# A change to a kernel

A Trainium2 kernel in raw Bass. Each change is traced through the code before it is run; then its result is given, and at the end why.

## The inputs

The reference program's inputs, by name, type and shape:

~~~text
x: float32 [8, 256, 256]
ctx_512: float32 [8, 64, 64]
L0_xattn_Wq: float32 [2048, 256]
L0_xattn_w_kc_q: float32 [16, 128, 192]
L0_xattn_w_kc_kv: float32 [16, 128, 64]
L0_xattn_W_qr: float32 [16, 192, 64]
L0_xattn_W_kr: float32 [16, 64, 64]
L0_xattn_Wo: float32 [256, 2048]
L0_ffn_w_gate_up: float32 [2048, 256]
L0_ffn_w_proj: float32 [256, 1024]
L1_xattn_Wq: float32 [2048, 256]
L1_xattn_w_kc_q: float32 [16, 128, 192]
L1_xattn_w_kc_kv: float32 [16, 128, 64]
L1_xattn_W_qr: float32 [16, 192, 64]
L1_xattn_W_kr: float32 [16, 64, 64]
L1_xattn_Wo: float32 [256, 2048]
L1_ffn_gate_w: float32 [8, 256]
L1_ffn_w1: float32 [8, 256, 176]
L1_ffn_w3: float32 [8, 256, 176]
L1_ffn_w2: float32 [8, 176, 256]
L1_ffn_sw1: float32 [256, 352]
L1_ffn_sw3: float32 [256, 352]
L1_ffn_sw2: float32 [352, 256]
L2_xattn_Wq: float32 [256, 256]
L2_xattn_Wkv_expand: float32 [512, 64]
L2_xattn_Wout: float32 [256, 256]
L2_ffn_Wg: float32 [704, 256]
L2_ffn_Wu: float32 [704, 256]
L2_ffn_Wd: float32 [256, 704]
L2_ffn_Wr: float32 [8, 256]
L2_ffn_Ag: float32 [8, 16, 256]
L2_ffn_Bg: float32 [8, 704, 16]
L2_ffn_Au: float32 [8, 16, 256]
L2_ffn_Bu: float32 [8, 704, 16]
L2_ffn_Ad: float32 [8, 16, 704]
L2_ffn_Bd: float32 [8, 256, 16]
L3_xattn_Wq: float32 [256, 256]
L3_xattn_Wkv_expand: float32 [512, 64]
L3_xattn_Wout: float32 [256, 256]
L3_ffn_gate_w: float32 [256, 8]
L3_ffn_gate_b: float32 [8]
L3_ffn_w1: float32 [8, 256, 1024]
L3_ffn_b1: float32 [8, 1024]
L3_ffn_w2: float32 [8, 1024, 256]
L3_ffn_b2: float32 [8, 256]
~~~

## The kernel

This version passes the check below. Parts that the changes do not touch are left out, as marked.

~~~python
from contextlib import ExitStack
import concourse.bass as bass
from concourse import mybir
F32 = mybir.dt.float32
BF16 = mybir.dt.bfloat16
F32R = mybir.dt.float32r
ALU = mybir.AluOpType
ACT = mybir.ActivationFunctionType
AX = mybir.AxisListType
LAYERS = 8
P = 128
NB = 8
SQ = 256
D = 256
KC = D // P
NT = NB * SQ // P
L = 64
# ... lines 18 to 21 left out
CQ = 192
# ... lines 23 to 25 left out
E = 8
TB = 512
NBLK = NB * SQ // TB
TPB = TB // P
CHOICES = 2
NG = CHOICES * NT + E - 1
EW = 32
I32, U32 = mybir.dt.int32, mybir.dt.uint32
# ... lines 34 to 39 left out
def pairs_of_steps(eng, first, step, last, count=NB):
# ... lines 41 to 54 left out
        def link(ins):
            done[0] += 1
            ins.then_inc(self.chain, 1)
            dve.wait_ge(self.chain, done[0])
# ... lines 59 to 74 left out
class Attention0:
    RAW = 3
    def __init__(self, c, ctx, arena):
# ... lines 78 to 80 left out
        ps = lambda n, s: ctx.enter_context(c.nc.psum_tensor(f"a0_{n}", s, F32))
# ... lines 82 to 84 left out
    def fold(self, d, ternary):
        nc, c, RAW = self.nc, self.c, self.RAW
        with ExitStack() as ctx:
# ... lines 88 to 98 left out
            with nc.Block() as block:
# ... lines 100 to 197 left out
                def _(act):
                    def z_copy(n):
                        act.wait_ge(z_ready, n + 1)
                        nc.scalar.activation(Z[:], PZ[0:HALF, 0:4 * C], ACT.Copy).then_inc(z_copied, 1)
                    def y_copy(n):
                        act.wait_ge(y_ready, n + 1)
                        nc.scalar.activation(Y, PY[:, 0:2 * C], ACT.Copy).then_inc(y_copied, 1)
                    def f_copy(n):
# ... lines 206 to 208 left out
                        nc.scalar.activation(NP[:, n % 2, :], PF[:, 0:3 * D], ACT.Copy).then_inc(f_copied, 1)
# ... lines 210 to 227 left out
                def _(dve):
# ... lines 229 to 235 left out
                    beside = (lambda: ternary.find_scale(dve, 0), lambda: ternary.round(dve, 0),
# ... lines 237 to 251 left out
    def run(self, ternary):
        nc, c = self.nc, self.c
        with ExitStack() as ctx:
# ... lines 255 to 257 left out
            S = self.arena[:, 0:2048].rearrange("p (t n) -> p t n", t=2)
            PT = self.arena[:, 2048:4096].rearrange("p (j s) -> p j s", j=NPAIR)
# ... lines 260 to 266 left out
            with nc.Block() as block:
# ... lines 268 to 329 left out
                def _(act):
# ... lines 331 to 336 left out
                    def exponential(b, t):
                        act.wait_ge(shifted, 2 * b + t + 1)
                        nc.scalar.activation(S[:, t, :], S[:, t, :], ACT.Exp).then_inc(exped, 1)
# ... lines 340 to 360 left out
                def _(dve):
                    def normalize(b):
                        if b >= 2:
                            dve.wait_ge(x_filled, b - 1)
                        for t in range(2):
                            n = 2 * b + t
                            nc.vector.tensor_scalar(xn[:, b % 2, t, :], c.X[:, n, :], c.mean[:, n:n + 1],
                                                    c.rstd[:, n:n + 1], ALU.subtract, ALU.mult).then_inc(normed, 1)
                    def shift(b, t):
                        n, src = 2 * b + t, heads(self.SC[:, t])
                        dve.wait_ge(scored, n + 1)
                        nc.vector.tensor_reduce(mx[:, t, :], src, AX.X, ALU.max).then_inc(maxed, 1)
# ... lines 373 to 375 left out
                        nc.vector.tensor_tensor(heads(S[:, t]), src, wide(mx[:, t]), ALU.subtract).then_inc(shifted, 1)
                    def invert(b, t):
                        n = 2 * b + t
                        dve.wait_ge(exped, n + 1)
                        nc.vector.tensor_reduce(sm[:, t, :], heads(S[:, t]), AX.X, ALU.add).then_inc(summed, 1)
# ... lines 381 to 424 left out
class EarlyWeights:
    RING = 3
    def __init__(self, c, ctx):
        n, self.c = self.RING * 1536, c
        self.arena = ctx.enter_context(c.nc.sbuf_tensor("arena", [P, n + NPAIR * (2 * HALF + C)], F32))
# ... lines 430 to 437 left out
class Attention1:
# ... lines 439 to 441 left out
    def __init__(self, c, ctx):
        self.c, self.nc = c, c.nc
        sb = lambda n, s: ctx.enter_context(c.nc.sbuf_tensor(f"a1_{n}", s, F32))
        ps = lambda n, s: ctx.enter_context(c.nc.psum_tensor(f"a1_{n}", s, F32))
# ... lines 446 to 451 left out
    def fold(self, d, early):
        nc, c, RAW = self.nc, self.c, early.RING
        with ExitStack() as ctx:
# ... lines 455 to 463 left out
            with nc.Block() as block:
# ... lines 465 to 562 left out
                def _(act):
                    norm.scalar(act)
                    for n in range(NPAIR):
                        for k in range(KC):
                            src = self.STG[:, k, 0:2 * CQ].rearrange("p (i n) -> p i n", i=2)
# ... lines 568 to 573 left out
                            nc.scalar.activation(out4[:, :, n % 2], src[:, :, 128:192].rearrange(
                                "p i (a q) -> p i a q", a=2), ACT.Copy).then_inc(m_copied, 1)
# ... lines 576 to 578 left out
                        nc.scalar.activation(NP[:, n % 2, :], self.TR[:, n % 2, :], ACT.Copy).then_inc(f_copied, 1)
# ... lines 580 to 585 left out
    def run(self, arena):
        nc, c, NCH = self.nc, self.c, self.NCH
        with ExitStack() as ctx:
# ... lines 589 to 592 left out
            QP, S, PT = (arena[:, i * 2048:(i + 1) * 2048] for i in range(3))
            QP, PT = (a.rearrange("p (j s) -> p j s", j=NPAIR) for a in (QP, PT))
            S = S.rearrange("p (t n) -> p t n", t=2)
# ... lines 596 to 604 left out
            with nc.Block() as block:
                @block.tensor
                def _(pe):
# ... lines 608 to 632 left out
                    def fold_rows(b, g):
# ... lines 634 to 637 left out
                        for j in (4 * g, 4 * g + 2):
                            for ab in range(2):
                                for i in range(2):
                                    for o in range(2):
                                        r, at = slice(64 * i, 64 * i + 64), (i + o) % 2 * C
                                        nc.tensor.matmul(out(j + o)[at:at + C], self.G[r, j + o, ab, :],
                                                         QR[r, j + o, ab, :], start=(j == 4 * g and ab == 0), stop=False,
                                                         skip_group_check=True)
                        for m in (2 * g, 2 * g + 1):
                            for ab in range(2):
                                for quarter in range(4):
                                    r, o, i = slice(32 * quarter, 32 * quarter + 32), quarter % 2, quarter // 2
                                    at = (i + o) % 2 * C
                                    ins = nc.tensor.matmul(out(2 * m + o)[at:at + C], self.G[r, NPAIR + m, ab, :],
                                                           QR[r, NPAIR + m, ab, :], start=False, stop=(ab == 1),
                                                           skip_group_check=True)
# ... lines 654 to 700 left out
                def _(act):
# ... lines 702 to 712 left out
                    def exponential(b, t):
                        act.wait_ge(shifted, 2 * b + t + 1)
                        nc.scalar.activation(S[:, t, :], S[:, t, :], ACT.Exp).then_inc(exped, 1)
# ... lines 716 to 737 left out
                def _(dve):
                    def normalize(b):
                        if b >= 2:
                            dve.wait_ge(x_filled, b - 1)
                        for t in range(2):
                            n = 2 * b + t
                            nc.vector.tensor_scalar(xn[:, b % 2, t, :], c.X[:, n, :], c.mean[:, n:n + 1],
                                                    c.rstd[:, n:n + 1], ALU.subtract, ALU.mult).then_inc(normed, 1)
# ... lines 746 to 760 left out
                    def shift(b, t):
                        n, src = 2 * b + t, heads(self.SC[:, t])
                        dve.wait_ge(scored, n + 1)
                        nc.vector.tensor_reduce(mx[:, t, :], src, AX.X, ALU.max).then_inc(maxed, 1)
# ... lines 765 to 767 left out
                        nc.vector.tensor_tensor(heads(S[:, t]), src, wide(mx[:, t]), ALU.subtract).then_inc(shifted, 1)
                    def invert(b, t):
                        n = 2 * b + t
                        dve.wait_ge(exped, n + 1)
                        nc.vector.tensor_reduce(sm[:, t, :], heads(S[:, t]), AX.X, ALU.add).then_inc(summed, 1)
# ... lines 773 to 807 left out
class HeadAttention:
    SCALE = 0.25
    def __init__(self, c, ctx, name, loaded, later=None):
# ... lines 811 to 813 left out
        sb = lambda n, s, d=F32: ctx.enter_context(nc.sbuf_tensor(f"{name}_{n}", s, d))
        ps = lambda n, s: ctx.enter_context(nc.psum_tensor(f"{name}_{n}", s, F32))
        sem = lambda n: c.sem(f"{name}_{n}")
# ... lines 817 to 825 left out
        self.S = sb("S", [P, 2, 2, H * L])
# ... lines 827 to 952 left out
    def act(self, act, norm):
        nc = self.nc
        def place_keys(g):
            act.wait_ge(self.w_loaded, self.loaded)
            act.wait_ge(self.k_ready, 1)
            src = self.SC[:, g, :].rearrange("p (b l) -> p b l", b=NB)
# ... lines 959 to 1014 left out
    def dve(self, dve, norm):
        nc, c = self.nc, self.c
        v = nc.vector
        def normalize(b, p):
            if b >= 2:
                dve.wait_ge(self.x_filled, b - 1)
            for t in range(2):
                v.tensor_scalar(self.xn[:, p, t, :], c.X[:, 2 * b + t, :], c.mean[:, 2 * b + t:2 * b + t + 1],
                                c.rstd[:, 2 * b + t:2 * b + t + 1], ALU.subtract, ALU.mult).then_inc(self.normed, 1)
# ... lines 1024 to 1031 left out
        def greatest(b, p, t):
            mx = self.mx[:, p, t, :].rearrange("p (r a) -> p r a", r=4)
            dve.wait_ge(self.scored, b + 1)
            v.tensor_reduce(mx, self.scores_of(t), AX.X, ALU.max).then_inc(self.maxed, 1)
        def shift(b, p, t):
            src, out = self.scores_of(t), self.shifted_of(p, t)
# ... lines 1038 to 1060 left out
        v.tensor_copy(self.ctx2[:].rearrange("p b (a l) -> p b a l", a=2),
                      c.ctxT[:, :, None, :].to_broadcast([P, NB, 2, L])).then_inc(self.masks_ready, 1)
        v.tensor_copy(self.idb[:], c.ident[:]).then_inc(self.masks_ready, 1)
        v.tensor_copy(self.maskb[:], c.causal[:, None, :].to_broadcast([P, 4, L])).then_inc(self.masks_ready, 1)
# ... lines 1065 to 1094 left out
    def run(self, norm):
        nc = self.nc
        with nc.sbuf_tensor(f"{self.name}_ctx2", [P, NB, 2 * L], F32) as self.ctx2, nc.Block() as block:
# ... lines 1098 to 1103 left out
def transpose_x(c, name, XT, rows=None, logits=None, loads=None, first_loads=None, keep=None):
# ... lines 1105 to 1108 left out
    with ExitStack() as ctx:
# ... lines 1110 to 1116 left out
        with nc.Block() as block:
            @block.vector
            def _(dve):
                norm.vector(dve)
                for t in range(NT):
                    nc.vector.tensor_scalar(xn[:, t, :], c.X[:, t, :], c.mean[:, t:t + 1], c.rstd[:, t:t + 1],
                                            ALU.subtract, ALU.mult).then_inc(normed, 1)
# ... lines 1124 to 1170 left out
            def _(act):
                norm.scalar(act)
                for b in range(NB):
                    act.wait_ge(filled, b + 1)
                    nc.scalar.activation(XT[:, :, b * SQ:(b + 1) * SQ],
                                         PX[:, b % 2, :].rearrange("p (k s) -> p k s", k=KC), ACT.Copy).then_inc(copied, 1)
                if logits:
                    act.wait_ge(quarters_ready, 1)
                    nc.scalar.activation(LT[:], PQ[:], ACT.Copy).then_inc(quarters_copied, 1)
def gated(c, ctx, name, XT, W1, W3, W2, n_ch, rms=False, on_pool=None, loads=None):
    nc = c.nc
    sb = lambda n, s, t=F32: ctx.enter_context(nc.sbuf_tensor(f"{name}_{n}", s, t))
    ps = lambda n, s: ctx.enter_context(nc.psum_tensor(f"{name}_{n}", s, F32))
# ... lines 1184 to 1188 left out
    if rms:
        HH, HL = sb("hidden_high", [P, 2, TB], F32R), sb("hidden_low", [P, 2, TB], F32R)
        SQH, SQA, ones = sb("squares", [P, 2, TB]), sb("square_sum", [P, TB]), sb("ones", [P, 2])
        PS = ps("sum_squares", [P, TPB])
# ... lines 1193 to 1199 left out
    with nc.Block() as block:
# ... lines 1201 to 1253 left out
        def _(act):
            if rms:
                act.wait_ge(ones_set, 2)
            with act.Fori(0, NBLK) as b:
                for ch in range(n_ch):
# ... lines 1259 to 1263 left out
                    if rms:
# ... lines 1265 to 1267 left out
                        nc.scalar.activation(HH[:, p, :], HS[:, p, :], ACT.Copy).then_inc(hh_done, 1)
# ... lines 1269 to 1273 left out
        def _(dve):
            if rms:
                nc.vector.memset(ones[:], 1.0).then_inc(ones_set, 1)
# ... lines 1277 to 1337 left out
class Ternary:
    NG = (2 * 1024 * D + D * 1024) // P // 64
# ... lines 1340 to 1348 left out
        sb = lambda n, s, t: ctx.enter_context(self.c.nc.sbuf_tensor(f"f0_{n}", s, t))
        N = self.N
        self.raw, self.m = self.c.head_w[:].rearrange("p (a g n) -> p a g n", a=2, n=64), sb("below", [P, N, 64], BF16)
# ... lines 1352 to 1360 left out
    def link(self, dve, ins):
        self.done += 1
        ins.then_inc(self.chain, 1)
        dve.wait_ge(self.chain, self.done)
# ... lines 1365 to 1368 left out
        link = lambda ins: self.link(dve, ins)
# ... lines 1370 to 1379 left out
    def round(self, dve, i):
        v, w, p = self.c.nc.vector, self.part(i), i % 2
        wide = lambda a: a[:, :, None].to_broadcast([P, self.N, 64])
        link = lambda ins: self.link(dve, ins)
        link(v.tensor_tensor(self.m[:], w, wide(self.gn), ALU.is_lt))
        link(v.tensor_tensor(self.r[:, p], w, wide(self.g), ALU.is_gt))
        v.tensor_tensor(self.r[:, p], self.r[:, p], self.m[:], ALU.subtract).then_inc(self.rounded, 1)
        dve.wait_ge(self.rounded, i + 1)
    def scale(self, pool, i):
# ... lines 1389 to 1393 left out
        g.tensor_tensor(r, r, w, ALU.subtract).then_inc(self.scaled, 1)
        pool.wait_ge(self.scaled, 3 * i + 2)
        g.tensor_tensor(w, w, r, ALU.add).then_inc(self.scaled, 1)
def turn_high_low(c, ternary, XH, XL, WGU, WP):
# ... lines 1398 to 1401 left out
    with ExitStack() as ctx:
# ... lines 1403 to 1405 left out
        PW = ctx.enter_context(nc.psum_tensor("f0_pw", [P, 2, 1024], BF16))
        in_turns = lambda weights, tokens: [weights(0), weights(1), tokens(0), tokens(1)] + [
            part(i) for i in range(2, 6) for part in (weights, tokens)] + [tokens(6), tokens(7)]
        with nc.Block() as block:
            @block.vector
            def _(dve):
                def normalize(b):
                    for t in range(2 * b, 2 * b + 2):
                        nc.vector.tensor_scalar(xn[:, t, :], c.X[:, t, :], c.mean[:, t:t + 1], c.rstd[:, t:t + 1],
                                                ALU.subtract, ALU.mult).then_inc(normed, 1)
                def low_part(b):
                    dve.wait_ge(x_copied, b + 1)
                    cols = slice(b * SQ, (b + 1) * SQ)
                    nc.vector.tensor_tensor(XL[:, :, cols], PX[:, b % RX, :].rearrange("p (k s) -> p k s", k=KC),
                                            XH[:, :, cols].bitcast(F32), ALU.subtract).then_inc(x_split, 1)
# ... lines 1421 to 1453 left out
            def _(act):
                def weights(f):
                    act.wait_ge(w_filled, f + 1)
                    if f < 4:
                        out, src = WGU[:, :, 512 * f:512 * (f + 1)], PW[:, f % 2, :].rearrange("p (k n) -> p k n", k=KC)
                    else:
                        out, src = WP[:, 4 * (f - 4):4 * (f - 3), :], PW[:, f % 2, :].rearrange("p (j n) -> p j n", j=4)
                    nc.scalar.activation(out, src, ACT.Copy).then_inc(w_copied, 1)
# ... lines 1462 to 1469 left out
def ternary_ffn(c, ternary, loads):
    nc = c.nc
    F = F0
    with ExitStack() as ctx:
        sb = lambda n, s, t: ctx.enter_context(nc.sbuf_tensor(f"f0_{n}", s, t))
        XH, XL = sb("x_high", [P, KC, NB * SQ], F32R), sb("x_low", [P, KC, NB * SQ], F32R)
        WGU = sb("wgu", [P, KC, 2 * F], F32R)
        WP = sb("wp", [P, F // P, D], F32R)
# ... lines 1478 to 1481 left out
class Router:
    def __init__(self, c, ctx, name, PL, renorm, bias=None, into=None):
        nc = c.nc
        sb = lambda n, s: ctx.enter_context(nc.sbuf_tensor(f"{name}_{n}", s, F32))
        self.c, self.PL, self.renorm, self.bias = c, PL, renorm, bias
        self.comb = into if into is not None else sb("comb", [P, NT, 4 * E])
        self.S3 = [P, NT, E]
        self.Pr, self.t0, self.second, self.first = (sb(n, self.S3) for n in ("probs", "rest", "second_at", "first_at"))
# ... lines 1490 to 1494 left out
    def link(self, dve, ins):
        self.done += 1
        ins.then_inc(self.chain, 1)
        dve.wait_ge(self.chain, self.done)
    def wide(self, a):
        return a[:, :, None].to_broadcast(self.S3)
    def pick(self, dve):
        v, Pr, m, r, wide = self.c.nc.vector, self.Pr, self.m, self.r, self.wide
        link = lambda ins: self.link(dve, ins)
        order = self.c.order[:, None, :].to_broadcast(self.S3)
        src = self.PL
        by_block = lambda a: a.rearrange("p (q i) e -> p q i e", q=NBLK)
        if self.bias is not None:
            link(v.tensor_tensor(by_block(Pr[:]), src,
                                 self.bias[:, None, None, :].to_broadcast([P, NBLK, TPB, E]), ALU.add))
            src = by_block(Pr[:])
# ... lines 1511 to 1527 left out
        for slot, where in enumerate((self.first, self.second)):
            v.tensor_copy(self.comb[:, :, slot * E:(slot + 1) * E], where[:]).then_inc(self.picked, 1)
        dve.wait_ge(self.picked, CHOICES)
    def weigh(self, dve):
        v, Pr, t0, m, r = self.c.nc.vector, self.Pr, self.t0, self.m, self.r
        link = lambda ins: self.link(dve, ins)
# ... lines 1534 to 1542 left out
        dve.wait_ge(self.combined, CHOICES)
# ... lines 1544 to 1547 left out
class SharedExpert:
    def __init__(self, c, ctx, name, XT, W1, W3, W2, n_ch, blocks, out, psum=None, loaded=None):
# ... lines 1550 to 1552 left out
        sb = lambda n, s: ctx.enter_context(c.nc.sbuf_tensor(f"{name}_{n}", s, F32))
        ps = lambda n, s: ctx.enter_context(c.nc.psum_tensor(f"{name}_{n}", s, F32))
# ... lines 1555 to 1559 left out
        sem = lambda n: c.sem(f"{name}_{n}")
# ... lines 1561 to 1584 left out
    def half_act(self, act, n):
# ... lines 1586 to 1591 left out
        self.nc.scalar.activation(self.UP[:, p, :], self.PU[:, p, :], ACT.Copy).then_inc(self.up_copied, 1)
    def rows_act(self, act, i):
        act.wait_ge(self.down_done, self.n_ch * (i + 1))
        b = self.blocks[i]
        self.nc.scalar.activation(self.out[:, b], self.PY, ACT.Copy).then_inc(self.y_copied, 1)
# ... lines 1597 to 1637 left out
def moe_gated_ffn(c, d):
    nc = c.nc
    n_ch, I, WX = 3, 176, 2 * 176
    with ExitStack() as ctx:
        sb = lambda n, s: ctx.enter_context(nc.sbuf_tensor(f"f1_{n}", s, F32))
        sem = lambda n: c.sem(f"f1_{n}")
        XT = sb("xT", [P, KC, NB * SQ])
# ... lines 1645 to 1647 left out
        YS = nc.dram_tensor("f1_results", ((CHOICES * NT + NG) * P, D), F32, kind="Internal").ap()
# ... lines 1649 to 1661 left out
        with nc.psum_tensor("f1_logits", [P, TPB, NBLK, EW], F32) as PL:
# ... lines 1663 to 1670 left out
        with ExitStack() as m:
            mb = lambda n, s: m.enter_context(nc.sbuf_tensor(f"f1_{n}", s, F32))
            ps = lambda n: m.enter_context(nc.psum_tensor(f"f1_{n}", [P, 2, 512], F32))
# ... lines 1674 to 1676 left out
            PX, PH, PT, PY = ps("rows_p"), ps("up_e"), ps("hidden_p"), ps("down_e")
# ... lines 1678 to 1687 left out
            with nc.Block(no_gpsimd_drain=True) as block:
# ... lines 1689 to 1719 left out
                def _(pe):
# ... lines 1721 to 1752 left out
                    def first():
# ... lines 1754 to 1769 left out
                    pe.wait_ge(xt_copied, NG)
                    pe.wait_ge(h_done, NG)
                    pe.wait_ge(ht_copied, NG)
# ... lines 1773 to 1775 left out
                def _(act):
                    def copy(g, p):
                        act.wait_ge(x_read, g + 1)
                        nc.scalar.activation(XGT[:, p, :], PX[:, p, 0:D], ACT.Copy).then_inc(xt_copied, 1)
# ... lines 1780 to 1784 left out
                    def copy_hidden(g, p):
                        act.wait_ge(ht_filled, g + 1)
                        nc.scalar.activation(HT[:, p, :], PT[:, p, 0:D], ACT.Copy).then_inc(ht_copied, 1)
                    def first():
# ... lines 1789 to 1806 left out
                def _(dve):
# ... lines 1808 to 1819 left out
                    def first():
# ... lines 1821 to 1828 left out
                    for q in range(NBLK):
                        dve.wait_ge(back[q], 16 * CHOICES)
# ... lines 1831 to 1847 left out
class LowRank:
# ... lines 1849 to 1853 left out
        sb = lambda n, s: ctx.enter_context(c.nc.sbuf_tensor(f"f2_{n}", s, F32))
        sem = lambda n: c.sem(f"f2_{n}")
# ... lines 1856 to 1859 left out
        self.comb, self.logits = sb("comb", [P, NT, 4 * E]), sb("logits_kept", [P, NT, E])
# ... lines 1861 to 1865 left out
    def work(self, ctx):
        sb = lambda n, s: ctx.enter_context(self.nc.sbuf_tensor(f"f2_{n}", s, F32))
        ps = lambda n, s: ctx.enter_context(self.nc.psum_tensor(f"f2_{n}", s, F32))
        sem = lambda n: self.c.sem(f"f2_{n}")
        self.router = Router(self.c, ctx, "f2", self.logits[:].rearrange("p (q i) e -> p q i e", q=NBLK),
                             renorm=False, into=self.comb)
# ... lines 1872 to 1888 left out
    def bank(self, b, ch, e=None):
# ... lines 1890 to 1896 left out
    def products(self, out, w, at, rhs, ch, first, last):
        if ch < self.CH - 1:
            return self.nc.tensor.matmul(out, w[:, at:at + P], rhs, start=first, stop=last)
        for h in range(2):
            ins = self.nc.tensor.matmul(out[h * 64:h * 64 + 64, 0:TB // 2], w[:, at:at + 64],
                                        rhs[:, h * (TB // 2):(h + 1) * (TB // 2)], start=first, stop=last)
        return ins
    def pe(self, pe):
        nc, CH = self.nc, self.CH
        def base(b, ch):
# ... lines 1907 to 1919 left out
        def turn_comb():
            pe.wait_ge(self.router.picked, CHOICES)
            pe.wait_ge(self.router.combined, CHOICES)
            for b in range(NBLK):
                ins = nc.tensor.transpose(self.PA[:, 0, b * P:(b + 1) * P],
                                          self.comb[:, TPB * b:TPB * (b + 1), :].rearrange("p t n -> p (t n)"),
# ... lines 1926 to 1940 left out
        def expert_down(n, e):
# ... lines 1942 to 1945 left out
            if ch < CH - 1:
                ins = nc.tensor.matmul(self.PA[:, e, :], self.AD[:, ch, :], self.HE[:, e, :], start=(ch == 0), stop=False,
                                       skip_group_check=True)
            else:
                for h in range(2):
                    half = slice(h * (TB // 2), (h + 1) * (TB // 2))
                    ins = nc.tensor.matmul(self.PA[:, e, half], self.AD[:, ch + h, :], self.HE[:, e, 0:TB // 2],
                                           start=False, stop=True, skip_group_check=True)
            ins.then_inc(self.ea_done, 1)
        def base_down(b, ch):
# ... lines 1956 to 1960 left out
            if ch < CH - 1:
                for t in range(TPB):
                    ins = nc.tensor.matmul(self.PY[:, t, :], h[:, t * P:(t + 1) * P], self.WD[:, ch, :],
                                           start=(ch == 0 and t % 2 == 0), stop=False, skip_group_check=True)
            else:
                for t in range(2):
                    for half in range(2):
                        rows = slice(64 * half, 64 * half + 64)
                        ins = nc.tensor.matmul(self.PY[:, 2 * half + t, :], h[rows, t * P:(t + 1) * P],
                                               self.WD[rows, ch, :], start=False, stop=False, skip_group_check=True)
            ins.then_inc(self.based, 1)
        def out_rank(b):
            pe.wait_ge(self.ta_summed, b + 1)
            for t in range(TPB):
                ins = nc.tensor.matmul(self.PY[:, t, :], self.TA[:, 0, t * P:(t + 1) * P], self.BD2[:], start=False,
                                       stop=True, skip_group_check=True)
            ins.then_inc(self.y_ready, 1)
        pe.wait_ge(self.loaded, 16 * 8)
        base(0, 0)
        base(0, 1)
        pe.wait_ge(self.bu_copied, 1)
        base(0, 2)
# ... lines 1983 to 1991 left out
        base(0, 3)
# ... lines 1993 to 1999 left out
        base(0, 4)
# ... lines 2001 to 2006 left out
        base(0, 5)
        pe.wait_ge(self.low_copied, 8)
        masks(3)
        for b in range(NBLK):
            for ch in range(CH):
                n = CH * b + ch
                if b + 1 < NBLK:
# ... lines 2014 to 2017 left out
                    base(b + 1, ch)
# ... lines 2019 to 2045 left out
    def act(self, act):
        nc, CH = self.nc, self.CH
        def base_copies(b, ch):
# ... lines 2049 to 2053 left out
            nc.scalar.activation(self.BG[:, at, 0:w], self.PG[:, s, 0:w], ACT.Copy).then_inc(self.bg_copied, 1)
# ... lines 2055 to 2057 left out
            nc.scalar.activation(self.BU[:, at, 0:w], self.PU[:, s, 0:w], ACT.Copy).then_inc(self.bu_copied, 1)
        def low_copies(b):
# ... lines 2060 to 2062 left out
            for i, out in ((0, self.PG), (1, self.PU)):
                act.wait_ge(self.low_ready, 2 * b + i + 1)
                nc.scalar.activation(self.LOW[:, b % 2, i, :], out[:, s, :], ACT.Copy, scale=2.0
                                     ).then_inc(self.low_copied, 1)
        def weight_copies(b):
            act.wait_ge(self.w_ready, b + 1)
            for r, bank in enumerate(self.mask_banks(b)):
                at = (TPB * b + r) * P
                act.wait_ge(self.low_masked, TPB * b + r + 1)
                nc.scalar.activation(self.WM[:, :, at:at + P], bank[:, 2 * P:4 * P].rearrange("p (e s) -> p e s", e=2),
                                     ACT.Copy, scale=2.0).then_inc(self.w_copied, 1)
        self.router.exponential(act)
# ... lines 2075 to 2080 left out
        nc.scalar.activation(self.CT[:], self.PA[:, 0, :], ACT.Copy).then_inc(self.ct_copied, 1)
# ... lines 2082 to 2101 left out
    def dve(self, dve):
        nc, c, CH = self.nc, self.c, self.CH
        v = nc.vector
        def mask(b):
            dve.wait_ge(self.w_ready, b + 1)
            dve.wait_ge(self.low_copied, 2 * b + 2)
            for r, bank in enumerate(self.mask_banks(b)):
                at = (TPB * b + r) * P
                S = [P, 2, 2, P]
                v.tensor_tensor(self.TM[:, :, :, at:at + P],
                                self.LOW[:, b % 2, None, :, r * P:(r + 1) * P].to_broadcast(S),
                                bank[:, 0:2 * P].rearrange("p (e s) -> p e s", e=2)[:, :, None, :].to_broadcast(S),
# ... lines 2114 to 2143 left out
        self.router.pick(dve)
        self.router.weigh(dve)
# ... lines 2146 to 2167 left out
        for ch in range(CH):
# ... lines 2169 to 2174 left out
                for e in range(2):
                    n = 2 * (CH * b + ch) + e
                    pool.wait_ge(self.es_done, n + 1)
                    pool.wait_ge(self.eu_done, n + 1)
                    if n >= 2:
                        pool.wait_ge(self.ea_done, n - 1)
                    nc.gpsimd.tensor_tensor(self.HE[:, e, 0:w], self.SG[:, e, 0:w], self.UU[:, e, 0:w], ALU.mult
                                            ).then_inc(self.eh_done, 1)
    def run(self):
        with self.nc.Block() as block:
            block.tensor(self.pe)
            block.scalar(self.act)
            block.vector(self.dve)
            block.gpsimd(self.pool)
            @block.sync
            def _(sp):
                sp.dma_start(self.c.head_w[:], self.d["a3_w"]).then_inc(self.c.head_loaded, 16)
def lora_ffn(c, d):
    with ExitStack() as ctx:
        low_rank = LowRank(c, ctx, d)
        with c.nc.psum_tensor("f2_logits", [P, TPB, NBLK, EW], F32) as PL:
            transpose_x(c, "f2", low_rank.XT, logits=(c.gate2, PL), loads=low_rank.load, keep=low_rank.logits)
        low_rank.work(ctx)
        low_rank.run()
def dispatch(c, ctx, name, make_router, loads=None, make_beside=None, first_rows=None, list_at=None, weigh_later=False,
             first_weights=None):
    nc = c.nc
    NC2 = CHOICES * NT
    keep = lambda n, s, t: ctx.enter_context(nc.sbuf_tensor(f"{name}_{n}", s, t))
    token_at, result_at = keep("token_at", [P, NG], U32), keep("result_at", [P, NG], U32)
    place_of = keep("place_of", [P, NC2], U32)
    expert_of, weight = keep("expert_of", [P, NG], I32), keep("weight", [P, NC2], F32)
    with ExitStack() as tmp:
        router = make_router(ctx if weigh_later else tmp)
        beside = make_beside(tmp) if make_beside else None
        comb = router.comb
        sb = lambda n, s: tmp.enter_context(nc.sbuf_tensor(f"{name}_{n}", s, F32))
        const = c.sort_const
        at = [0]
        def part(n):
# ... lines 2215 to 2236 stand in the diff
        taken_ready, ranked, spread_ready, listed = (c.sem(f"{name}_{n}") for n in (
            "taken_ready", "ranked", "spread_ready", "listed"))
        tile_known, lane_known = c.sem(f"{name}_tile_known"), c.sem(f"{name}_lane_known")
        id_ready, n_parts = c.sem(f"{name}_id_ready"), 4
        def weigh(dve):
            router.weigh(dve)
            for ch in range(CHOICES):
                ins = nc.vector.tensor_reduce(weight[:, ch * NT:(ch + 1) * NT], comb[:, :, (2 + ch) * E:(3 + ch) * E],
                                              AX.X, ALU.add)
            return ins
        with nc.Block(no_gpsimd_drain=True) as block:
            if loads:
                block.sync(loads)
            @block.gpsimd
            def _(pool):
                if beside:
                    beside.pool_first(pool)
                pool.wait_ge(tile_known, 1)
                for ch in range(CHOICES):
                    half = slice(ch * NT, (ch + 1) * NT)
                    nc.gpsimd.tensor_tensor(id_parts[:, half, 0, :], in_tile[:, half, :],
                                            ids[:, half, None].to_broadcast([P, NT, NG]), ALU.mult
                                            ).then_inc(id_ready, 1)
                if beside:
                    beside.pool(pool)
                if first_rows:
                    pool.wait_ge(tokens_known, 1)
# ... lines 2264 to 2269 stand in the diff
                act.wait_ge(tile_known, 1)
                nc.scalar.activation(id_parts[:, :, 1, :], in_tile, ACT.Copy, scale=ids[:, NC2:NC2 + 1]
                                     ).then_inc(id_ready, 1)
                if beside:
                    beside.act(act, 1)
                if first_weights:
                    act.wait_ge(experts_known, 1)
                    first_weights(act, expert_of)
            @block.tensor
# ... lines 2279 to 2288 stand in the diff
                for n in range(NC2):
                    pe.wait_ge(spread_ready, n // (NC2 // n_parts) + 1)
                    ins = nc.tensor.matmul(PL.rearrange("p a g -> p (a g)"), at_lane[:, n, :],
                                           id_parts[:, n].rearrange("p a g -> p (a g)"), start=(n == 0),
                                           stop=(n == NC2 - 1))
                ins.then_inc(listed, 1)
                if beside:
                    beside.pe(pe, 2)
            @block.vector
            def _(dve):
                done = [0]
                v = nc.vector
                def link(ins):
                    done[0] += 1
                    ins.then_inc(chain, 1)
# ... lines 2304 to 2319 stand in the diff
                                     tiles[:, None, :].to_broadcast([P, E, E]), ALU.mult))
                link(v.tensor_reduce(first[:], pair[:], AX.X, ALU.add))
# ... lines 2322 to 2349 stand in the diff
                                     tile_starts[:, 0:NG, None].to_broadcast(S), ALU.is_le))
                link(v.tensor_reduce(ef[:], done_tiles[:], AX.X, ALU.add))
                v.tensor_copy(expert_of[:], ef[:]).then_inc(experts_known, 1)
                dve.wait_ge(experts_known, 1)
                dve.wait_ge(listed, 1)
                link(v.tensor_copy(ef[:], PL[:, 1, :]))
                link(v.scalar_tensor_tensor(ef[:], PL[:, 0, :], float(P), ef[:], ALU.mult, ALU.add))
                link(v.tensor_scalar(second[:], PL[:, 0, :], float(NT), None, ALU.is_ge))
                v.scalar_tensor_tensor(token_at[:], second[:], -float(NT * P), ef[:], ALU.mult, ALU.add
                                       ).then_inc(tokens_known, 1)
                link(v.tensor_scalar(free[:], PL[:, 2, :], -1.0, 1.0, ALU.mult, ALU.add))
                link(v.tensor_tensor(free[:], free[:], spare, ALU.mult))
                if list_at:
                    link(v.tensor_copy(second_part[:], PL[:, 0, :]))
                    link(v.scalar_tensor_tensor(list_at[:], PL[:, 1, :], float(NC2), second_part[:], ALU.mult, ALU.add))
                    link(v.tensor_tensor(ef[:], ef[:], free[:], ALU.add))
                    link(v.scalar_tensor_tensor(result_at[:], second[:], -float(NT * P), ef[:], ALU.mult, ALU.add))
                else:
                    link(v.tensor_tensor(result_at[:], ef[:], free[:], ALU.add))
                if not weigh_later:
                    weigh(dve)
    return token_at, result_at, weigh if weigh_later else place_of, expert_of, weight
def piped_tiles(eng, first, step, ahead, ring=2):
    first()
    loops = (NG - ahead) // ring
    with eng.Fori(0, loops) as i:
        for p in range(ring):
            step(ring * i + p, i, p)
    for g in range(ring * loops, NG):
        step(g, g // ring, g % ring)
def exists(g):
    return not isinstance(g, int) or g < NG
GELU_F = 1024
GELU_CH = GELU_F // P
GELU_STATIC = KC * GELU_F + GELU_CH
def gelu_up_weights(c, ctx, d):
    c.gelu_up = ctx.enter_context(c.nc.sbuf_tensor("f3_w1", [P, E, GELU_STATIC], F32))
    c.gelu_loaded = c.sem("f3_w_loaded")
    def load(sp):
        for e in range(E):
            sp.dma_start(c.gelu_up[:, e, :], d["f3_w1"][e]).then_inc(c.gelu_loaded, 16)
    return load
def moe_gelu_ffn(c, d, out):
    nc = c.nc
    n_ch = GELU_CH
    with ExitStack() as ctx:
        sb = lambda n, s: ctx.enter_context(nc.sbuf_tensor(f"f3_{n}", s, F32))
        sem = lambda n: c.sem(f"f3_{n}")
# ... lines 2398 to 2402 left out
        WD = nc.dram_tensor("f3_weights", (CHOICES * NT * P, 1), F32, kind="Internal").ap()
# ... lines 2404 to 2409 left out
        def first_weights(act, expert_of):
            act.wait_ge(w_loaded, 16 * E)
            e = act.value_load(expert_of[0:1, 0:1], min_val=0, max_val=E - 1)
            nc.scalar.activation(WS0[:], W1[:, ds(e, 1), :].rearrange("p a d -> p (a d)"), ACT.Copy
# ... lines 2414 to 2417 left out
        with nc.psum_tensor("f3_logits", [P, TPB, NBLK, EW], F32) as PL:
            with nc.sbuf_tensor("f3_xT", [P, KC, NB * SQ], F32) as XT:
# ... lines 2420 to 2425 left out
            router = lambda tmp: Router(c, tmp, "f3", by_tokens(PL), renorm=True, bias=small[:, KC * EW:KC * EW + E])
            list_at = ctx.enter_context(nc.sbuf_tensor("f3_list_at", [P, NG], U32))
            token_at, result_at, weigh, expert_of, weight = dispatch(
                c, ctx, "f3", router, loads=load, first_rows=first_rows, list_at=list_at, weigh_later=True,
                first_weights=first_weights)
        with ExitStack() as m:
            mb = lambda n, s: m.enter_context(nc.sbuf_tensor(f"f3_{n}", s, F32))
            ps = lambda n, s: m.enter_context(nc.psum_tensor(f"f3_{n}", s, F32))
            XGT, WS = mb("rows_t", [P, 2, D]), (WS0, mb("w_static1", [P, GELU_STATIC]))
            HS, YB = mb("hidden", [P, 2, n_ch * P]), mb("rows_out", [P, RING, D])
            WT, BW = mb("list_weights", [P, NG]), mb("bias_weighted", [P, 2, D])
# ... lines 2437 to 2444 left out
            with nc.Block(no_gpsimd_drain=True) as block:
                @block.gpsimd
                def _(pool):
# ... lines 2448 to 2450 left out
                    for g in range(RING, NG + lag):
                        if g < NG:
# ... lines 2453 to 2457 left out
                        if n < NG:
# ... lines 2459 to 2472 left out
                    landed(NG - 1)
# ... lines 2474 to 2483 left out
                def _(pe):
# ... lines 2485 to 2512 left out
                    def first():
# ... lines 2514 to 2522 left out
                    piped_tiles(pe, first, step, 2, RING)
                @block.scalar
                def _(act):
                    def copy(g, p):
                        act.wait_ge(x_read, g + 1)
                        nc.scalar.activation(XGT[:, p, :], PX[:, p, 0:D], ACT.Copy).then_inc(xt_copied, 1)
# ... lines 2529 to 2537 left out
                    def first():
# ... lines 2539 to 2546 left out
                    piped_tiles(act, first, step, 2, RING)
                @block.vector
                def _(dve):
# ... lines 2550 to 2566 left out
                    def first():
# ... lines 2568 to 2576 left out
                    piped_tiles(dve, first, step, 2, RING)
class Setup:
    def __init__(self, c, place):
        self.c = c
        self.rot, self.trig = place[:, 0, 0:2, :].rearrange("p a (b l) -> p (a b) l", l=L), place[:, 1, 0, 0:2 * L].rearrange(
# ... lines 2582 to 2595 left out
    def rotate(self, dve):
        c, nc, rot, trig = self.c, self.c.nc, self.rot, self.trig
        dve.wait_ge(c.loads, 96)
        nc.vector.tensor_tensor(rot[:], rot[:], trig[:, 1:2, :].to_broadcast([P, NB, L]), ALU.mult
                                ).then_inc(self.m_sem, 1)
        nc.vector.tensor_tensor(c.kvr[:], c.ctxT[:], trig[:, 0:1, :].to_broadcast([P, NB, L]), ALU.mult
# ... lines 2602 to 2609 left out
    for n, after in zip(numbers, numbers[1:] + [None]):
# ... lines 2611 to 2625 left out
def program(nc, d, out, layers):
    with ExitStack() as ctx:
# ... lines 2628 to 2640 left out
        def sem(name):
            c.handles.append(nc.alloc_semaphore(name=name))
            return c.handles[-1]
        c.sem = sem
        sb = lambda n, s, t=F32: ctx.enter_context(nc.sbuf_tensor(n, s, t))
        c.X = sb("X", [P, NT, D])
# ... lines 2647 to 2650 left out
        c.stats = sb("stats", [P, NT, 6])
        c.mean, c.rstd = sb("mean", [P, NT]), sb("rstd", [P, NT])
        c.tmp0, c.tmp1 = sb("tmp0", [P, NT]), sb("tmp1", [P, NT])
# ... lines 2654 to 2656 left out
        c.sort_const = sb("sort_const", [P, 2 * P + (NG + 1) + CHOICES * NT + 1 + E * E + NG])
# ... lines 2658 to 2807 left out
~~~

## The check

Each version is built for the chip and then run in the instruction-level simulator with its race detector on. The run must end, and the outputs must be finite and agree with the reference within bounds. A version can fail by a data race, a semaphore race, a deadlock, NaN or inf, wrong values, a read of memory that it has not written, or a refusal by the build. The simulator fills memory that was never written with NaN and refuses most reads of bytes that still belong to an earlier tile. The race detector takes semaphore waits and drains, with what follows from them, as order. Queue order serves between TensorE's matmuls and transposes, except in the row-tile case below; on another engine it does not order a compute instruction's write after an earlier compute instruction's read, whatever the distance. It also counts as data races, when nothing orders them, two engines on one PSUM bank and 32-partition quadrant, reads included; two matmuls from different row tiles of one tiling mode into one bank and quadrant; and two Pool instructions in which different Q7 cores both read or both write the same 16 partitions, the cores being counted from each operand's start partition. A wait on an engine's compute instruction covers its earlier compute instructions. Most reads of SBUF or PSUM bytes last written under another tensor's name are refused, padding included.

## Change 1, to the kernel above

~~~diff
--- before.py
+++ after.py
@@ -2215,22 +2215,28 @@
             at[0] += n
             return const[:, at[0] - n:at[0]]
         below, lanes, tile_starts, ids, before, spare = (part(n) for n in (P, P, NG + 1, NC2 + 1, E * E, NG))
-        ones = sb("ones", [P, P])
-        taken, total, scan, place = (sb(n, [P, NT, E]) for n in ("taken", "total", "scan", "place"))
+        taken, place = sb("taken", [P, NT, CHOICES, E]), sb("place", [P, NT, E])
         full = sb("full", [P, E, NT])
         tiles, first, end = sb("tiles", [P, E]), sb("first", [P, E]), sb("end", [P, E])
         pair = sb("pair", [P, E, E])
         pos = sb("pos", [P, CHOICES, NT])
         sh = lambda n, s: tmp.enter_context(nc.sbuf_tensor(f"{name}_{n}", s, BF16))
-        reached = sh("reached", [P, NC2, NG + 1])
+        ones, below_b, lanes_b = (sh(n, [P, P]) for n in ("ones", "below", "lanes"))
+        chosen, chosen_sum = sh("chosen", [P, NT, E]), sh("chosen_sum", [P, E])
+        tile_base = tmp.enter_context(nc.sbuf_tensor(f"{name}_tile_base", [P, NC2], U32))
         id_parts = sh("id_parts", [P, NC2, 3, NG])
         in_tile = id_parts[:, :, 2, :]
-        lane, passed = sb("lane", [P, NC2]), sb("passed", [P, NC2])
+        lane, base = sh("lane", [P, NC2]), sb("base", [P, NC2])
         at_lane = sh("at_lane", [P, NC2, P])
         done_tiles, ef = sb("done_tiles", [P, NG, E - 1]), sb("expert_f", [P, NG])
         second, free, second_part = (sb(n, [P, NG]) for n in ("second", "free", "second_part"))
         sorting = tmp.enter_context(nc.psum_tensor(f"{name}_sorting", [P, 512], F32))
-        PR, PS = sorting[:, 0:NT * E], sorting[:, NT * E:2 * NT * E]
+        PR = sorting[:, 0:NT * E]
+        if beside:
+            PS = sorting[:, NT * E:NT * E + E]
+        else:
+            PS = tmp.enter_context(nc.psum_tensor(f"{name}_totals", [P, 512], F32))[:, 0:E]
+        consts_ready = c.sem(f"{name}_consts_ready")
         PL = sorting[:, 2 * NT * E:2 * NT * E + 3 * NG].rearrange("p (a g) -> p a g", a=3)
         tokens_known, experts_known = c.sem(f"{name}_tokens_known"), c.sem(f"{name}_experts_known")
         chain = c.sem(f"{name}_sort_chain")
@@ -2264,6 +2270,8 @@
                     first_rows(token_at)
             @block.scalar
             def _(act):
+                nc.scalar.activation(below_b[:], below, ACT.Copy).then_inc(consts_ready, 1)
+                nc.scalar.activation(lanes_b[:], lanes, ACT.Copy).then_inc(consts_ready, 1)
                 router.exponential(act)
                 if beside:
                     beside.act(act, 0)
@@ -2279,10 +2287,23 @@
             def _(pe):
                 if beside:
                     beside.pe(pe, 0)
-                pe.wait_ge(taken_ready, 1)
-                flat = taken[:].rearrange("p t e -> p (t e)")
-                nc.tensor.matmul(PR, below, flat, start=True, stop=True)
-                nc.tensor.matmul(PS, ones[:], flat, start=True, stop=True).then_inc(ranked, 1)
+                flat = chosen[:].rearrange("p t e -> p (t e)")
+                def totals():
+                    return nc.tensor.matmul(PS, ones[:], chosen_sum[:], start=True, stop=True)
+                def ranks():
+                    for k in range(1, NT):
+                        nc.tensor.matmul(PR[:, k * E:], ones[:], flat[:, 0:(NT - k) * E], start=(k == 1), stop=False,
+                                         skip_group_check=True)
+                    ins = nc.tensor.matmul(PR, below_b[:], flat, start=False, stop=True, skip_group_check=True)
+                    return ins
+                pe.wait_ge(consts_ready, 2)
+                pe.wait_ge(taken_ready, 2)
+                if beside:
+                    ranks()
+                    totals().then_inc(ranked, 2)
+                else:
+                    totals().then_inc(ranked, 1)
+                    ranks().then_inc(ranked, 1)
                 if beside:
                     beside.pe(pe, 1)
                 pe.wait_ge(id_ready, 1 + CHOICES)
@@ -2304,16 +2325,12 @@
                     dve.wait_ge(chain, done[0])
                 link(v.memset(ones[:], 1.0))
                 router.pick(dve)
-                v.tensor_tensor(taken[:], router.first[:], router.second[:], ALU.add).then_inc(taken_ready, 1)
+                v.tensor_tensor(chosen[:], router.first[:], router.second[:], ALU.add).then_inc(taken_ready, 1)
+                dve.wait_ge(taken_ready, 1)
+                link(v.tensor_reduce(tiles[:], chosen[:].rearrange("p t e -> p e t"), AX.X, ALU.add))
+                v.tensor_copy(chosen_sum[:], tiles[:]).then_inc(taken_ready, 1)
                 dve.wait_ge(ranked, 1)
-                link(v.tensor_copy(total[:].rearrange("p t e -> p (t e)"), PS))
-                src, dst = total, scan
-                for k in (1, 2, 4, 8):
-                    link(v.tensor_copy(dst[:, 0:k], src[:, 0:k]))
-                    link(v.tensor_tensor(dst[:, k:NT], src[:, k:NT], src[:, 0:NT - k], ALU.add))
-                    src, dst = dst, (place if dst is scan else scan)
-                scanned, other = src, dst
-                link(v.tensor_tensor(full[:], scanned[:, NT - 1, :, None].to_broadcast([P, E, NT]),
+                link(v.tensor_tensor(full[:], PS[:, :, None].to_broadcast([P, E, NT]),
                                      tile_starts[:, None, 0:NT].to_broadcast([P, E, NT]), ALU.is_gt))
                 link(v.tensor_reduce(tiles[:], full[:], AX.X, ALU.add))
                 link(v.tensor_tensor(pair[:], before.rearrange("p (a b) -> p a b", a=E),
@@ -2322,28 +2339,26 @@
                 link(v.tensor_tensor(end[:], first[:], tiles[:], ALU.add))
                 link(v.tensor_scalar(first[:], first[:], float(P), None, ALU.mult))
                 link(v.tensor_scalar(end[:], end[:], float(P), None, ALU.mult))
-                link(v.tensor_tensor(other[:], scanned[:], total[:], ALU.subtract))
-                link(v.tensor_tensor(other[:].rearrange("p t e -> p (t e)"), other[:].rearrange("p t e -> p (t e)"),
-                                     PR, ALU.add))
-                link(v.tensor_tensor(other[:], other[:], first[:, None, :].to_broadcast([P, NT, E]), ALU.add))
-                for ch in range(CHOICES):
-                    link(v.tensor_tensor(taken[:], other[:], comb[:, :, ch * E:(ch + 1) * E], ALU.mult))
-                    link(v.tensor_reduce(pos[:, ch, :], taken[:], AX.X, ALU.add))
+                dve.wait_ge(ranked, 2)
+                link(v.tensor_tensor(place[:], PR.rearrange("p (t e) -> p t e", e=E),
+                                     first[:, None, :].to_broadcast([P, NT, E]), ALU.add))
+                link(v.tensor_tensor(taken[:], place[:, :, None, :].to_broadcast([P, NT, CHOICES, E]),
+                                     comb[:, :, 0:CHOICES * E].rearrange("p t (c e) -> p t c e", e=E), ALU.mult))
+                link(v.tensor_reduce(pos[:].rearrange("p c t -> p t c"), taken[:], AX.X, ALU.add))
                 flat = pos[:].rearrange("p c t -> p (c t)")
-                v.tensor_copy(place_of[:], flat)
-                S = [P, NC2, NG + 1]
-                link(v.tensor_tensor(reached[:], flat[:, :, None].to_broadcast(S),
-                                     tile_starts[:, None, :].to_broadcast(S), ALU.is_ge))
-                v.tensor_tensor(in_tile, reached[:, :, 0:NG], reached[:, :, 1:NG + 1], ALU.subtract
-                                ).then_inc(tile_known, 1)
-                link(v.tensor_reduce(passed[:], reached[:], AX.X, ALU.add))
-                v.scalar_tensor_tensor(lane[:], passed[:], -float(P), flat, ALU.mult, ALU.add).then_inc(lane_known, 1)
+                link(v.tensor_copy(place_of[:], flat))
+                link(v.tensor_scalar(tile_base[:], place_of[:], 7, 7, ALU.logical_shift_right, ALU.logical_shift_left))
+                link(v.tensor_copy(base[:], tile_base[:]))
+                S = [P, NC2, NG]
+                v.tensor_tensor(in_tile, base[:, :, None].to_broadcast(S), tile_starts[:, None, 0:NG].to_broadcast(S),
+                                ALU.is_equal).then_inc(tile_known, 1)
+                v.tensor_tensor(lane[:], flat, base[:], ALU.subtract).then_inc(lane_known, 1)
                 dve.wait_ge(lane_known, 1)
-                dve.wait_ge(tile_known, 1)
+                dve.wait_ge(consts_ready, 2)
                 w = NC2 // n_parts
                 for q in range(n_parts):
                     v.tensor_tensor(at_lane[:, q * w:(q + 1) * w], lane[:, q * w:(q + 1) * w, None]
-                                    .to_broadcast([P, w, P]), lanes[:, None, :].to_broadcast([P, w, P]),
+                                    .to_broadcast([P, w, P]), lanes_b[:, None, :].to_broadcast([P, w, P]),
                                     ALU.is_equal).then_inc(spread_ready, 1)
                 S = [P, NG, E - 1]
                 link(v.tensor_tensor(done_tiles[:], end[:, None, 0:E - 1].to_broadcast(S),
~~~

### Trace

1. The hunks, in order.
 - Allocations: F32 `ones`, `total`, `scan` and `passed` go, and so does bf16 `reached`. `taken` becomes [P,16,2,8]. New bf16 `ones`, `below_b`, `lanes_b`, `chosen`, `chosen_sum`, `lane`; F32 `base`; U32 `tile_base`. `PS` shrinks to 8 columns, in the sorting bank with `beside`, else in its own bank. New semaphore `consts_ready`.
 - ACT: two copies of constants at block start.
 - PE: one rank matmul becomes 16, plus `totals`, with two orders and different `ranked` increments.
 - DVE, first part: `chosen` and `chosen_sum` are made and the scan is removed.
 - DVE, second part: `place`, `pos`, shifts for `tile_base`, `is_equal` for `in_tile`, a subtraction for `lane`, and `lanes_b` for `at_lane`.

2. Sizes. NT=16, E=8, NC2=32, NG=39. PR takes columns 0:128, PS 128:136, PL 256:373, so the bank of 512 holds them. `totals` costs one bank only without `beside`. In f3 the printed neighbour is `f3_logits`, 4*4*32*4 = 2048 bytes, also one bank. In SBUF, `reached` (2560 bytes), `total` and `scan` (1024) go. Additions are `below_b`, `lanes_b`, `chosen` at 256 each, 512 more for `taken`, and small items, so the growth is negative.

3. Does the rank arithmetic match the scan? For k=1, `PR[:, 8:]` gets ones times `flat[:, 0:120]`. For k=8, `PR[:, 64:]` gets `flat[:, 0:64]`. For k=15, `PR[:, 120:]` gets `flat[:, 0:8]`. Tile t thus receives the sums of tiles 0..t-1, and `below_b` adds the lower lanes. This equals the old `scanned - total + PR`. Tile 0 gets only the `below_b` term.

4. Do the PSUM bits allow that? k=1 has `start=True`: it clears the whole bank's bits and overwrites 8:128. Later k values accumulate inside 8:128. The final matmul covers 0:128 with `start=False`. The Trainium skill (PSUM page) states that a clear bit means overwrite and a set bit means add. Columns 0:8 are overwritten, and the rest are added to. A stale value in tile 0 is excluded by the clear at k=1.

5. Can `totals` with `start=True` damage PR? With `beside` it shares the bank, but it comes after `ranks()`. It clears bits and not data, and PR receives nothing more. Without `beside` it comes first, in another bank. PL's later `start=(n == 0)` is likewise harmless to data. Group checking: `ranks` passes `skip_group_check=True` and its last matmul stops over all of PR. Whether the check of the unskipped `totals` looks at those is not printed; the closing stop spans every column that `ranks` writes.

6. Bank conflicts between PE and DVE. With `beside`, the only increment of `ranked` is 2, on `totals`, so `dve.wait_ge(ranked, 1)` passes only after both groups. Without it, 1 arrives after `totals`; DVE reads bank `totals` while PE fills `sorting`, a different bank. DVE reads PR after `wait_ge(ranked, 2)`. PE's next write into the bank is PL, after `spread_ready` reaches 1. That increment follows the chained read of PR into `place`, so no overlap remains.

7. Is an increment of 2 legal, and are the waits unambiguous? The Trainium skill's overview says compute semaphores increment by 1. It names no refusal, and whether the builder or the ISA field takes 2 is not shown, so a risk stays. For races: all `ranked` increments come from PE in order, `taken_ready` gets both from DVE with a wait between, and `consts_ready` gets both from ACT. Each threshold is met by one definite instruction.

8. DVE first part. `chosen` increments `taken_ready` to 1, DVE waits for it, then reduces "p t e -> p e t" over t into F32 `tiles` through `link`. A copy makes `chosen_sum` and raises it to 2; PE waits 2. Counts reach at most 16, exact in bf16. The reduce writes F32, so there is no low-precision accumulation. `tiles` is rewritten after `full`: is that ordered after the copy's read? The copy's increment is waited by PE, whose `ranked` DVE waits on, so it is. `ones` is linked before all of this, hence covered for PE.

9. ACT copies. `below` and `lanes` are read at block start with no wait in the block. Formerly PE read `below` after `taken_ready` and DVE read `lanes` late. The load of `sort_const` and its wait are in omitted lines. No other wait for that load appears in the printed dispatch code, on DVE either, which suggests it is finished before this block, although `router.pick` is partly omitted. Values are 0/1 and 0..127, exact in bf16. PE and DVE both wait `consts_ready` 2 before using the copies. ACT depends on nobody there, so no cycle arises.

10. `full` compares `PS[:, :, None]` with multiples of 128; the totals are identical to the old last scan row. `PS` is one PSUM input and the other is SBUF, which is legal. `place` also has one PSUM input.

11. `taken` multiplies `place[:, :, None, :]` by `comb` as (t, c, e): three free dimensions, the same count as the passing `TM` write uses with its [P,2,2,P] operands. Strides are (8,0,1) and (32,8,1). Slots 0:8 and 8:16 are first and second choice, waited for inside `pick`. The reduce yields [P,16,2] into `pos` viewed "p t c", so `flat` is choice-major as before.

12. Shift. `place_of` is U32 and now linked. A shift right by 7 and then left by 7 gives 128*floor(pos/128). The Trainium skill says that in raw-bit mode an immediate is a raw 32-bit pattern; an integer 7 suits that. If it were encoded as float 7.0, the amount would saturate and give 0. The code writes `7` here and `float(P)`, `1.0` elsewhere, so an integer encoding is intended; the builder's choice is not visible. Position 300 gives 256, the last possible tile start is 38*128 = 4864, and both fit bf16's eight significant bits.

13. `in_tile` is 1 where base equals a tile start; the old difference of thresholds gave the same single 1. `lane` is 300-256 = 44, at most 127, exact. Both take two F32 inputs and write bf16; Pool's `in_tile` by `ids` already mixes bf16 and F32 inputs. `base` is linked before both readers.

14. The removed `dve.wait_ge(tile_known, 1)`: does DVE read `in_tile` later? No, its readers are Pool, ACT and PE. Pool and ACT wait on `tile_known`, and PE waits on their `id_ready` 3. `lane` is waited on before `at_lane`. Nothing later overwrites `pos`, `base` or `in_tile`. `place_of` keeps the same values.

15. Matmul dtypes: `ones` with `chosen` or `chosen_sum`, and `below_b` with `chosen`, are all bf16 into F32 PSUM. No reader of the removed `total`, `scan`, `reached` or `passed` remains.

16. Weighing: no race, cycle, wrong index or inexact number was found. What stays open is the increment of 2, the shift immediate, and the unseen load wait for ACT. The riskiest access is the sharing of one bank by PR, PS and PL; it is closed by `ranks()` before `totals().then_inc(ranked, 2)` and by PL's wait on `spread_ready`. The forecast is a pass.

Verdict before the run: it passes the check (chance of passing: 80 in 100).

### Result

The version produced NaN or inf.

~~~text
NonfiniteError: f1_results has 131072 nan elements, 100%
~~~

## Trying a fix

`f1_results` is read where never written: 131072 is likely one TB by D read, 512 * 256. The old `passed` summed all thresholds in `reached`, including `tile_starts[0]`, which must be 0 for `in_tile` and `full`. It was therefore floor(pos/128) + 1, and the old `lane` was pos mod 128 minus 128. The matching `lanes` must run from -128 to -1. The new `v.tensor_tensor(lane[:], flat, base[:], ALU.subtract)` gives 0..127, so `is_equal` never matches, `at_lane` and `PL` are zero, `free` is one everywhere, and every `result_at` is `spare`. No token's row is written. A repair must supply the missing -128. Doing it at `lane` leaves the omitted constant and its copy `lanes_b` alone. The other printed positions use no lane number.

~~~diff
--- before.py
+++ after.py
@@ -2353,5 +2353,5 @@
                 v.tensor_tensor(in_tile, base[:, :, None].to_broadcast(S), tile_starts[:, None, 0:NG].to_broadcast(S),
                                 ALU.is_equal).then_inc(tile_known, 1)
-                v.tensor_tensor(lane[:], flat, base[:], ALU.subtract).then_inc(lane_known, 1)
+                v.scalar_tensor_tensor(lane[:], flat, -float(P), base[:], ALU.add, ALU.subtract).then_inc(lane_known, 1)
                 dve.wait_ge(lane_known, 1)
                 dve.wait_ge(consts_ready, 2)
~~~

Position 300 now gives 300 - 128 - 256 = -84, the value the old formula gave with `passed` equal to 3. All values -128..-1 are exact in bf16, in `lane` and in `lanes_b`. The instruction count, waits and memory stay the same, and the operand order follows the removed line. What the NaN could still hide is the encoding of the shift immediate 7 and a race or value fault in the later layers. Neither is indicated, so a pass is likely. Chance of passing: 86 in 100.

The patched version passed the check.

The pass bears out the offset and the one-line patch, which cures the fault and gives up nothing of the change; the version was not run on a chip. It also shows that the increment of 2 and the shift by 7 pass the check. That no token's row was written rests on the left-out contents of `spare`. "the operand order follows the removed line" holds for the line that the patch removes; in the line that change 1 removed, `flat` was the second tensor.

## Why change 1 failed

The rule is that both sides of an `ALU.is_equal` must count from one origin. It comes from the code: `at_lane` compares `lane` with a constant that the change only copies to bf16, so `lane` must keep its old origin. Before the change, `passed` protected the match, because its extra 1, times `-float(P)`, carried the offset. A chip would be harmed too: by the same arithmetic it would route no token and use stale rows (not run).

The trace in hindsight. Step 13 went wrong: "`lane` is 300-256 = 44, at most 127, exact." It checked that the value was exact but never compared it with the removed formula. Step 9 had already stated that `lanes` holds 0..127, which is false: the old `lane` ran from -128 to -1 and matched it. Step 16 therefore missed the wrong index, and its forecast was wrong.

The removed lines and the pass of the kernel before the change were enough to settle the origin. Step 15 noted that no reader of `passed` remains, but did not ask what its extra 1 had contributed. Step 16 left the increment of 2, the shift immediate and the load wait for ACT open; all three stand unchanged in the patched version. The `in_tile` half of step 13 holds, as do the rank sums of step 3.

To carry over. When a change replaces a computed index that is later matched with `ALU.is_equal` against an unprinted constant that the change leaves as it was, put one number through the old and the new formula and require the same result, since the old formula is what fixes the constant's origin.
